# Final row loads and output stores of the second feed-forward stage shared between the SP and ACT queues

A Trainium2 kernel in raw Bass, reviewed for correctness before it was run.

## The reference

~~~python
import numpy as np
import jax
import jax.numpy as jnp
def _softmax(x, axis=-1):
    return jax.nn.softmax(x, axis=axis)
def _gelu(x):
    return jax.nn.gelu(x, approximate=True)
def _silu(x):
    return jax.nn.silu(x)
def _sigmoid(x):
    return jax.nn.sigmoid(x)
def _layernorm(x, axis=-1, eps=1e-05):
    m = jnp.mean(x, axis=axis, keepdims=True)
    v = jnp.var(x, axis=axis, keepdims=True)
    return (x - m) / jnp.sqrt(v + eps)
def _scatter_add(tgt, idx, src, axis=0):
    return tgt.at[idx].add(src)
def _segment_sum(src, seg, n):
    return jax.ops.segment_sum(src, seg, n)
kernel_name = 'mk_macaron_d1_jaxref_r8_c78214'
def setup_inputs(seed: int=0):
    np.random.seed(seed)
    _w = jnp.asarray
    def _L0_attn_setup():
        import jax, jax.numpy as jnp
        import numpy as np
        import math
        DIM = 128
        NUM_HEADS = 8
        HEAD_DIM = DIM // NUM_HEADS // 2
        DEPTH = 6
        LAMBDA_INIT = 0.8 - 0.6 * math.exp(-0.3 * DEPTH)
        EPS = 1e-05
        key = jax.random.key(seed)
        ks = jax.random.split(key, 10)
        B, S = (2, 256)
        x = jax.random.normal(ks[0], (B, S, DIM), dtype=jnp.float32)
        sc = DIM ** (-0.5)
        Wq = jax.random.normal(ks[1], (DIM, DIM), dtype=jnp.float32) * sc
        Wk = jax.random.normal(ks[2], (DIM, DIM), dtype=jnp.float32) * sc
        Wv = jax.random.normal(ks[3], (DIM, DIM), dtype=jnp.float32) * sc
        Wo = jax.random.normal(ks[4], (DIM, DIM), dtype=jnp.float32) * sc
        lq1 = jax.random.normal(ks[5], (HEAD_DIM,), dtype=jnp.float32) * 0.1
        lk1 = jax.random.normal(ks[6], (HEAD_DIM,), dtype=jnp.float32) * 0.1
        lq2 = jax.random.normal(ks[7], (HEAD_DIM,), dtype=jnp.float32) * 0.1
        lk2 = jax.random.normal(ks[8], (HEAD_DIM,), dtype=jnp.float32) * 0.1
        return {'x': x, 'Wq': Wq, 'Wk': Wk, 'Wv': Wv, 'Wo': Wo, 'lq1': lq1, 'lk1': lk1, 'lq2': lq2, 'lk2': lk2}
    _L0_attn_in = _L0_attn_setup()
    def _L0_ffn_setup():
        import jax, jax.numpy as jnp
        import numpy as np
        E = 8
        K = 2
        D = 128
        F = 512
        EPS = 1e-05
        def _layernorm(h, g, b):
            mu = h.mean(axis=-1, keepdims=True)
            var = ((h - mu) ** 2).mean(axis=-1, keepdims=True)
            return (h - mu) * jax.lax.rsqrt(var + EPS) * g[:, None, :] + b[:, None, :]
        key = jax.random.key(seed)
        ks = jax.random.split(key, 8)
        B, S = (2, 256)
        x = jax.random.normal(ks[0], (B, S, D), dtype=jnp.float32)
        Wr = jax.random.normal(ks[1], (D, E), dtype=jnp.float32) / np.sqrt(D)
        br = jnp.zeros((E,), dtype=jnp.float32)
        W1 = jax.random.normal(ks[2], (E, D, F), dtype=jnp.float32) / np.sqrt(D)
        b1 = jnp.zeros((E, F), dtype=jnp.float32)
        g1 = jnp.ones((E, F), dtype=jnp.float32)
        be1 = jnp.zeros((E, F), dtype=jnp.float32)
        W2 = jax.random.normal(ks[3], (E, F, D), dtype=jnp.float32) / np.sqrt(F)
        b2 = jnp.zeros((E, D), dtype=jnp.float32)
        g2 = jnp.ones((E, D), dtype=jnp.float32)
        be2 = jnp.zeros((E, D), dtype=jnp.float32)
        return {'x': x, 'Wr': Wr, 'br': br, 'W1': W1, 'b1': b1, 'g1': g1, 'be1': be1, 'W2': W2, 'b2': b2, 'g2': g2, 'be2': be2}
    _L0_ffn_in = _L0_ffn_setup()
    _d = {'L0_attn_x': _L0_attn_in['x'], 'L0_attn_Wq': _L0_attn_in['Wq'], 'L0_attn_Wk': _L0_attn_in['Wk'], 'L0_attn_Wv': _L0_attn_in['Wv'], 'L0_attn_Wo': _L0_attn_in['Wo'], 'L0_attn_lq1': _L0_attn_in['lq1'], 'L0_attn_lk1': _L0_attn_in['lk1'], 'L0_attn_lq2': _L0_attn_in['lq2'], 'L0_attn_lk2': _L0_attn_in['lk2'], 'L0_ffn_Wr': _L0_ffn_in['Wr'], 'L0_ffn_br': _L0_ffn_in['br'], 'L0_ffn_W1': _L0_ffn_in['W1'], 'L0_ffn_b1': _L0_ffn_in['b1'], 'L0_ffn_g1': _L0_ffn_in['g1'], 'L0_ffn_be1': _L0_ffn_in['be1'], 'L0_ffn_W2': _L0_ffn_in['W2'], 'L0_ffn_b2': _L0_ffn_in['b2'], 'L0_ffn_g2': _L0_ffn_in['g2'], 'L0_ffn_be2': _L0_ffn_in['be2']}
    _x0 = _d['L0_attn_x']
    _d['L0_attn_x'] = jax.random.normal(jax.random.fold_in(jax.random.key(seed), 1), (8, 256, 128), dtype=_x0.dtype)
    del _x0
    return _d
def reference(L0_attn_x, L0_attn_Wq, L0_attn_Wk, L0_attn_Wv, L0_attn_Wo, L0_attn_lq1, L0_attn_lk1, L0_attn_lq2, L0_attn_lk2, L0_ffn_Wr, L0_ffn_br, L0_ffn_W1, L0_ffn_b1, L0_ffn_g1, L0_ffn_be1, L0_ffn_W2, L0_ffn_b2, L0_ffn_g2, L0_ffn_be2):
    def _L0_attn_ref(x, Wq, Wk, Wv, Wo, lq1, lk1, lq2, lk2):
        import jax, jax.numpy as jnp
        import numpy as np
        import math
        DIM = 128
        NUM_HEADS = 8
        HEAD_DIM = DIM // NUM_HEADS // 2
        DEPTH = 6
        LAMBDA_INIT = 0.8 - 0.6 * math.exp(-0.3 * DEPTH)
        EPS = 1e-05
        B, S, D = x.shape
        H, hd = (NUM_HEADS, HEAD_DIM)
        scaling = hd ** (-0.5)
        q = (x @ Wq.T).reshape(B, S, 2 * H, hd).transpose(0, 2, 1, 3) * scaling
        k = (x @ Wk.T).reshape(B, S, 2 * H, hd).transpose(0, 2, 1, 3)
        v = (x @ Wv.T).reshape(B, S, H, 2 * hd).transpose(0, 2, 1, 3)
        scores = jnp.einsum('bhqd,bhkd->bhqk', q, k)
        scores = jnp.nan_to_num(scores)
        causal = jnp.triu(jnp.full((S, S), -jnp.inf, dtype=scores.dtype), 1)
        attn = jax.nn.softmax(scores + causal, axis=-1)
        lam1 = jnp.exp(jnp.sum(lq1 * lk1))
        lam2 = jnp.exp(jnp.sum(lq2 * lk2))
        lam = lam1 - lam2 + LAMBDA_INIT
        attn = attn.reshape(B, H, 2, S, S)
        w = attn[:, :, 0] - lam * attn[:, :, 1]
        o = jnp.einsum('bhqk,bhkd->bhqd', w, v)
        o = o * jax.lax.rsqrt(jnp.mean(o * o, axis=-1, keepdims=True) + EPS)
        o = o * (1.0 - LAMBDA_INIT)
        o = o.transpose(0, 2, 1, 3).reshape(B, S, H * 2 * hd)
        return o @ Wo.T
    def _L0_ffn_ref(x, Wr, br, W1, b1, g1, be1, W2, b2, g2, be2):
        import jax, jax.numpy as jnp
        import numpy as np
        E = 8
        K = 2
        D = 128
        F = 512
        EPS = 1e-05
        def _layernorm(h, g, b):
            mu = h.mean(axis=-1, keepdims=True)
            var = ((h - mu) ** 2).mean(axis=-1, keepdims=True)
            return (h - mu) * jax.lax.rsqrt(var + EPS) * g[:, None, :] + b[:, None, :]
        B, S, _ = x.shape
        xt = x.reshape(-1, D)
        logits = xt @ Wr + br
        p = jax.nn.softmax(logits, axis=-1)
        probs, idx = jax.lax.top_k(p, K)
        probs = probs / probs.sum(axis=-1, keepdims=True)
        h = jnp.einsum('td,edf->etf', xt, W1) + b1[:, None, :]
        h = _layernorm(jax.nn.relu(h), g1, be1)
        y = jnp.einsum('etf,efd->etd', h, W2) + b2[:, None, :]
        y = _layernorm(jax.nn.relu(y), g2, be2)
        gate = (jax.nn.one_hot(idx, E, dtype=x.dtype) * probs[..., None]).sum(axis=1)
        out = jnp.einsum('te,etd->td', gate, y)
        return out.reshape(B, S, D)
    x = L0_attn_x
    x = x + 0.5 * _L0_ffn_ref(_layernorm(x, axis=-1), L0_ffn_Wr, L0_ffn_br, L0_ffn_W1, L0_ffn_b1, L0_ffn_g1, L0_ffn_be1, L0_ffn_W2, L0_ffn_b2, L0_ffn_g2, L0_ffn_be2)
    x = x + _L0_attn_ref(_layernorm(x, axis=-1), L0_attn_Wq, L0_attn_Wk, L0_attn_Wv, L0_attn_Wo, L0_attn_lq1, L0_attn_lk1, L0_attn_lq2, L0_attn_lk2)
    x = x + 0.5 * _L0_ffn_ref(_layernorm(x, axis=-1), L0_ffn_Wr, L0_ffn_br, L0_ffn_W1, L0_ffn_b1, L0_ffn_g1, L0_ffn_be1, L0_ffn_W2, L0_ffn_b2, L0_ffn_g2, L0_ffn_be2)
    return x
_drawn_inputs = setup_inputs
def setup_inputs(seed=0):
    import zlib
    import numpy as np
    out = dict(_drawn_inputs(seed))
    spreads = {'L0_ffn_br': (0.0, 0.1),
     'L0_ffn_b1': (0.0, 0.1),
     'L0_ffn_g1': (1.0, 0.2),
     'L0_ffn_be1': (0.0, 0.1),
     'L0_ffn_b2': (0.0, 0.1),
     'L0_ffn_g2': (1.0, 0.2),
     'L0_ffn_be2': (0.0, 0.1)}
    factors = {'L0_attn_lq1': 3.871, 'L0_attn_lk1': 3.058}
    for name, (base, spread) in spreads.items():
        noise = np.random.default_rng([zlib.crc32(name.encode()), seed]).standard_normal(out[name].shape)
        drawn = base * np.exp(spread * noise) if base else spread * noise
        out[name] = jnp.asarray(drawn.astype(out[name].dtype))
    for name, factor in factors.items():
        out[name] = (out[name] * factor).astype(out[name].dtype)
    return out
~~~

## The kernel before

This version passed the check below.

Parts that the change does not touch are left out, as marked.

~~~python
from contextlib import ExitStack
import math
import concourse.bass as bass
from concourse import mybir
F32 = mybir.dt.float32
BF16 = mybir.dt.bfloat16
I32 = mybir.dt.int32
U32 = mybir.dt.uint32
ALU = mybir.AluOpType
ACT = mybir.ActivationFunctionType
X = mybir.AxisListType.X
P = 128
BATCH, SEQ, DIM = 8, 256, 128
TOK = BATCH * SEQ
TT = TOK // P
NE, TOPK, FF = 8, 2, 512
FC = FF // P
SLOT_TILES = TOPK * TOK // P + NE - 1
PAIRS = (SLOT_TILES + 1) // 2
EPS = 1e-5
BIG = 3.0e38
HEADS, HD, SUB = 8, 8, 16
VD = DIM // HEADS
SLOTS, MAXSLOT = 8, 6
LAMBDA_INIT = 0.8 - 0.6 * math.exp(-0.3 * 6)
GUARD = 2.0 ** 60
A_STEPS, B_STEPS, D_STEPS = 8, 3, 5
PACK = 8
YBASE = TOPK * TT
YRING = 4
ROW = DIM + 1
HALF = TT // 2
NOWHERE = 16384.0
AHEAD = 6
TABLES = (0, 2 * AHEAD, SLOT_TILES)
def experts(eng, eid, n, count):
    v = eng.value_load(eid[0:1, bass.ds(n, 1)], min_val=0, max_val=NE ** PACK - 1)
    return [(v >> (3 * k)) & (NE - 1) for k in range(count)]
class Steps:
    def __init__(self, eng, sem, n=0):
        self.eng, self.sem, self.n = eng, sem, n
    def __call__(self, ins):
        self.begin(ins)
# ... lines 44 to 47 left out
    def settle(self):
        self.eng.wait_ge(self.sem, self.n)
class LoopSteps:
    def __init__(self, eng, sem):
        self.eng, self.sem, self.base, self.n = eng, sem, 0, 0
    def start(self, base, n=0):
        self.base, self.n = base, n
# ... lines 55 to 60 left out
    def settle(self):
        self.eng.wait_ge(self.sem, self.base + self.n)
class RunSteps(LoopSteps):
    def start(self, base, n=0):
        pass
def build(nc, x, Wq, Wk, Wv, Wo, lq1, lk1, lq2, lk2, Wr, br, W1, b1, g1, be1, W2, b2, g2, be2, out, stages=("f1", "at", "f2")):
    with ExitStack() as ctx:
        def sb(name, shape, dt=F32):
            return ctx.enter_context(nc.sbuf_tensor(name, shape, dt))
        def sem(name):
            return ctx.enter_context(nc.semaphore(name))
        banks = ctx.enter_context(nc.psum_tensor("bank", [P, 8, 512], F32))
        bank = [banks[:, i, :] for i in range(8)]
        quad = banks[:, 3:7, :]
        xn_dram = nc.dram_tensor("xn_scratch", [TOK, DIM], F32).ap()
        y_dram = nc.dram_tensor("y_scratch", [YBASE + TOPK * TOK + 40 * P, DIM], F32).ap()
        xr_dram = nc.dram_tensor("xr_scratch", [NE * TOK + (NE - 1) * P, ROW], F32).ap()
        xs = sb("xs", [P, TT, DIM])
        row_buf = [sb(f"row_buf{i}", [P, HALF * TOPK * ROW]) for i in range(2)]
        xn = row_buf[0][:, 0:TT * DIM].rearrange("p (t d) -> p t d", d=DIM)
# ... lines 81 to 205 left out
        s_mask = sem("s_mask")
        s_out = sem("s_out")
        s_diag = sem("s_diag")
        ident16 = sb("ident16", [P, P], BF16)
# ... lines 210 to 221 left out
        amv = sb("amv", [P, 2, 2])
        ave = sb("ave", [P, 2])
        ars = sb("ars", [P, 2])
        axT = sb("axT", [P, 2 * P])
        cmat = hT[:, 0, 1, 0:P]
        qk = hT[:, 0, 0, :].rearrange("p (a u d) -> p a u d", a=2, u=2)
        part = hT[:, 1].bitcast(BF16).rearrange("p j f -> p (j f)")[:, 0:3 * 4 * DIM].rearrange("p (j w e) -> p j w e", j=3, w=2)
        q6 = sb("q6", [P, 2 * SUB, SLOTS, HD], BF16)
        k6 = sb("k6", [P, 2 * SUB, SLOTS, HD], BF16)
        vaug = sb("vaug", [P, 2, 2, HEADS, 32])
        oTs = turned_o[:, 0:2 * 2 * 2 * P].rearrange("p (s a e) -> p s a e", s=2, a=2)
        kT = wide16[:].rearrange("p (u g e) -> p u g e", u=2, g=HEADS)
        qT = wide32[:].bitcast(BF16).rearrange("p (u g e) -> p u g e", u=2, g=HEADS)
        mxT = sb("mxT", [P, 3 * P], BF16)
        sel = sb("sel", [P, HEADS], BF16)
        sel2 = sb("sel2", [P, 2, HEADS])
        mx = sb("mx", [P, 2 * SUB])
        mpart = sb("mpart", [P, 2, P], BF16)
        diag8 = early[:, 0:TT * P].rearrange("p (t k e) -> p t k e", k=TOPK, e=P)
        yk_last = early[:, TT * P:].rearrange("p (t k e) -> p t k e", k=TOPK, e=P)
        prob = early[:].rearrange("p (g s e) -> p g s e", g=HEADS, s=2)
        rsum = sb("rsum", [P, 2, SUB])
        ow = sb("ow", [P, 2, SUB, VD])
        od = sb("od", [P, 2, HEADS, VD])
        osq = turned_o[:, 2 * 2 * 2 * P:].rearrange("p (u a e) -> p u a e", u=2, a=HEADS)
        oms = sb("oms", [P, 2 * HEADS])
        orr = sb("orr", [P, 2 * HEADS])
        vnew = sb("vnew", [P, 2, DIM])
        oT = sb("oT", [P, 2 * P])
        a_names = ("wT wTc lam lame var rs xn xTp xTc proj qkv vc kcopy kTp kTc qTp qTc s smax mparts mTp mTc "
                   "st prob o oTv ot ow msq rms onorm oTp oTc res x2 vaug astep bstep dstep").split()
        A = {n: sem(f"at_{n}") for n in a_names}
        names = {"f1": "xnst oh slotp", "f2": "base pos sc"}
        common = ("mv sd xn xnTp xnTc lgp top gexp picked rankp slot eid "
                  "xg0 xg1 xg2 xg3 xTp xTc h relu bn mv1 sq1 hTp hTc A ya mv2 sq2 yz yf yst0 yst1 "
                  "dest yld0 yld1 pcomb comb lstep gsum gTp gTc be2 be2a")
        sems = {k: {n: sem(f"{k}_{n}") for n in f"{names[k]} {common}".split()} for k in stages if k != "at"}
        block = ctx.enter_context(nc.Block())
        N_IDENT, N_REP, N_EPS, N_MASK, N_CENTER, N_ROWS, NCONST = 1, 2, 3, 5, 6, 12, 16
        NMASK, NBIAS = 18, 10
        ROWS = 16 * 2 * TOPK
        EMPTIED = 16 + 16 * (NE + 1)
        def landed(b):
            return (b // 2 + b % 2) * ROWS
        def first_row(t, k):
            u = TOPK * t + k
            return sems["f1"][f"xg{u}"], 16 * len(range(u, SLOT_TILES, 4)) + 16
        def loads(b):
            ring = (sems["f2"]["yld0"], sems["f2"]["yld1"], sems["f1"]["dest"], s_ld_w2)
            return ring[b % 4], 16 * (b // 4 + 1) + (16 if b % 4 == 3 else 0)
        def moe_sync(sp, S, first):
            if first:
                sp.wait_ge(S["xn"], TT)
                sp.dma_start(xn_dram.rearrange("(p t) d -> p t d", p=P), xn).then_inc(S["xnst"], 16)
            if first:
                for p in range(PAIRS):
                    k = min(2, SLOT_TILES - 2 * p)
                    sp.wait_ge(S["yf"], p + 1)
                    sp.dma_start(y_dram[2 * p * P:(2 * p + k) * P, :].rearrange("(j p) d -> p j d", p=P), yo[:, p % 2, 0:k, :]
                                 ).then_inc(S[f"yst{p % 2}"], 16)
                    if p % 2 == 1 and p // 2 <= NE:
                        empty_rows(sp, sems["f2"], p // 2)
                return
            for d in range(BATCH - 2):
                second_copies(sp, S, d)
            for q in range(2):
                load_tiles(sp, S, q)
            sp.wait_ge(S["yst0"], 16 * PAIRS)
            sp.wait_ge(S["yst1"], 16 * (SLOT_TILES - PAIRS))
            rows_y = y_dram[YBASE:YBASE + TOPK * TOK, :].rearrange("(p a) d -> p a d", p=P)
            for b in LOAD_ORDER:
                loaded, full = loads(b)
                if b >= 4:
                    sp.wait_ge(loaded, full - 16)
                sp.dma_start(yk_last[:, 2 * b:2 * b + 2].rearrange("p t k d -> p (t k) d"), rows_y[:, 4 * b:4 * b + 4, :]).then_inc(loaded, 16)
            for b in STORE_ORDER:
                sp.wait_ge(S["comb"], COMBINED[b])
                sp.dma_start(out[b].rearrange("(u p) d -> p u d", p=P), xs[:, 2 * b:2 * b + 2, :]).then_inc(s_out, 16)
        def load_tiles(sp, S, q):
            a, b = TABLES[q], TABLES[q + 1]
            where = lambda n: sp.value_load(addr[0:1, n:n + 1], min_val=0, max_val=(NE * TT + NE - 2) * P)
            sp.wait_ge(S["slot"], q + 2)
            first = [where(n) for n in range(a, a + 4)]
            sp.wait_ge(*scattered(q))
            for n in range(a, b):
                p = n // 2
                v = first[n - a] if n < a + 4 else where(n)
                if p >= 2:
                    sp.wait_ge(S["xTp"], p - 1)
                    sp.wait_ge(S["dest"], p - 1)
                sp.dma_start(xgw[:, n % 4, :], xr_dram[bass.ds(v, P), :]).then_inc(S[f"xg{n % 4}"], 16)
        SCATTERED_BY = (0, 10, TT)
        def scattered(q):
            semaphore, rows_before = (first_row(0, 0), (sems["f2"]["sc"], 0))[q]
            return semaphore, rows_before + 16 * TOPK * (SCATTERED_BY[q + 1] - SCATTERED_BY[q])
        def empty_rows(sp, S, e):
            sp.wait_ge(S["base"], 2)
            n = TT if e < NE else NE - 1
            sp.dma_start(xr_dram[e * TOK:e * TOK + n * P, :].rearrange("(p c) w -> p (c w)", p=P), row_buf[1][:, 0:n * ROW]
                         ).then_inc(sems["f1"]["xnst"], 16)
        def second_copies(sp, S, d):
            sp.wait_ge(S["xn"], 2 * d + 2)
            sp.wait_ge(sems["f1"]["xnst"], EMPTIED + 16 * d)
            r = rows_of[d // 4][:, 2 * (d % 4):2 * (d % 4) + 2, :, 0:DIM]
            sp.dma_start(r[:, :, 1, :], r[:, :, 0, :]).then_inc(sems["f1"]["xnst"], 16)
        def row_numbers(pool, half):
            return pool.iota(rows_of[half][:, :, :, DIM], pattern=[[TOPK, HALF], [1, TOPK]], base=YBASE + TOPK * HALF * half,
                             channel_multiplier=TOPK * TT, allow_small_or_imprecise_dtypes=True)
        def scatter(pool, S, t):
            pool.wait_ge(S["pos"], 2 * (t // 2) + 2)
            pool.wait_ge(S["xn"], t + 1)
            if t == 0:
                pool.wait_ge(sems["f1"]["xnst"], EMPTIED)
            if t == HALF:
                pool.wait_ge(S["base"], 6)
            for k in range(TOPK):
                if k and t < 12:
                    pool.wait_ge(sems["f1"]["xnst"], EMPTIED + 16 * (t // 2 + 1))
                c = k * TT + t
                pool.indirect_dma_start(out=xr_dram, out_offset=bass.IndirectOffsetOnAxis(ap=slot2[:, c:c + 1], axis=0),
                                        in_=rows_of[t // HALF][:, t % HALF, k, :], in_offset=None
                                        ).then_inc(scattered(sum(t >= n for n in SCATTERED_BY[1:]))[0], 16)
        def moe_gpsimd(pool, S, first):
            if not first:
                tiles = [range(min(2, SLOT_TILES - 2 * p)) for p in range(PAIRS)]
                def numbers(p):
                    for j in tiles[p]:
                        pool.wait_ge(S[f"xg{2 * (p % 2) + j}"], 16 * (p // 2 + 1))
                    for j in tiles[p]:
                        n = 2 * p + j
                        last = pool.tensor_scalar(dest_u[:, n:n + 1], xgw[:, n % 4, DIM:ROW], spare[:, n:n + 1], None, ALU.min)
                    last.then_inc(S["dest"], 1)
                def outgoing(p):
                    pool.wait_ge(S["dest"], p + 1)
                    pool.wait_ge(S["yf"], p + 1)
                    for j in tiles[p]:
                        pool.indirect_dma_start(out=y_dram, out_offset=bass.IndirectOffsetOnAxis(ap=dest_u[:, 2 * p + j:2 * p + j + 1], axis=0),
                                                in_=yo[:, p % 2, j, :], in_offset=None).then_inc(S[f"yst{p % 2}"], 16)
                pool.wait_ge(S["base"], 3)
                numbers(0)
                numbers(1)
                numbers(2)
                numbers(3)
                scatter(pool, S, 12)
                scatter(pool, S, 13)
# ... lines 367 to 382 left out
            def gather(n, u):
                pool.indirect_dma_start(out=xg[:, u, :], out_offset=None, in_=xn_dram,
                                        in_offset=bass.IndirectOffsetOnAxis(ap=slot_u[:, n:n + 1], axis=0)
                                        ).then_inc(S[f"xg{u}"], 16)
            tiles = [range(min(2, SLOT_TILES - 2 * p)) for p in range(PAIRS)]
            for n in range(4):
                gather(n, n)
# ... lines 390 to 393 left out
            F = sems["f2"]
# ... lines 395 to 430 left out
        COUNTED = (4, BATCH - 1)
# ... lines 432 to 558 left out
        def moe_scalar(act, S, first):
# ... lines 560 to 568 left out
                        act.copy(cols[:], bank[6][:, 0:96]).then_inc(s_colc, 1)
                        act.wait_ge(s_cols, 2)
                        act.copy(be2p[:], bank[7][:, 0:DIM]).then_inc(s_colc, 1)
                turned_rows(act, S, 3, first)
                hidden_weights_back(act, range(0, 3))
                act.wait_ge(s_ld_w2, 16)
                w2g = w2c[:].rearrange("p (a d) -> p a d", d=DIM)
                w2v = w2s[:].rearrange("p a c d -> p (a c) d")
                def scaled(h):
                    for a in range(16 * h, 16 * h + 16):
                        last = act.activation(w2g[:, a, :], w2v[:, a, :], ACT.Copy, scale=cols[:, a:a + 1])
                    last.then_inc(s_w2g, 1)
                scaled(0)
                hidden_weights_back(act, range(3, 6))
                scaled(1)
                act.wait_ge(S["top"], 1)
                act.activation(gden[:], mw[:], ACT.Exp).then_inc(S["gexp"], 1)
                act.wait_ge(A["lam"], 1)
                act.activation(lam_e[:], lam_s[:], ACT.Exp).then_inc(A["lame"], 1)
                act.activation(spad, eps_c[:], ACT.Sqrt)
                act.wait_ge(s_const, NCONST)
                own_rows(act, 0)
                hidden_weights_back(act, range(6, 8))
            def gates_turned():
                act.wait_ge(S["gTp"], 1)
                act.copy(gsT[:], gates_bank(first)).then_inc(S["gTc"], 1)
            if first:
                gates_turned()
            copy_xT, relu, copy_hT, sqrt1, sqrt2, finish = scalar_pair(act, S, first)
            def body(n, u, kx=2, kh=2, k=2, lag=True):
                copy_hT(n, u, k)
                if kx:
                    copy_xT(n + 2, u, kx)
                sqrt1(n, u, k)
                if lag:
                    sqrt2(n - 1, 1 - u)
                if kh:
                    relu(n + 1, 1 - u, kh)
                if lag:
                    finish(n - 1, 1 - u)
            if first:
                copy_xT(0, 0)
                own_rows(act, 1)
                def own_b2(h):
                    act.wait_ge(s_b2m, h + 1)
                    act.copy(b2p[:, 512 * h:512 * h + 512], bank[6 + h][:]).then_inc(s_mixed, 1)
                own_b2(0)
                relu(0, 0)
                own_b2(1)
                copy_xT(1, 1)
                own_bias(act, 0, 4)
                body(0, 0, lag=False)
                own_bias(act, 4, 10)
                body(1, 1)
                own_bias(act, 10, 16)
            with act.Fori(1 if first else AHEAD // 2, PAIRS // 2 - 2) as i:
                for u in range(2):
                    body(i * 2 + u, u)
            left = [min(2, max(0, SLOT_TILES - 2 * p)) for p in range(PAIRS + 2)]
            for n in range(PAIRS - 4, PAIRS):
                body(n, n % 2, kx=left[n + 2], kh=left[n + 1], k=left[n])
                if n == PAIRS - 3 and not first:
                    gates_turned()
            sqrt2(PAIRS - 1, (PAIRS - 1) % 2, left[PAIRS - 1])
            finish(PAIRS - 1, (PAIRS - 1) % 2, left[PAIRS - 1])
            if not first:
                gate_diagonals(act, (4, 5, 12, 13))
        def turn_rows(pe, S, g, first):
            pe.wait_ge(S["xn"], 4 * g + 4)
            for j in range(4):
                last = pe.transpose(turn_bank(g)[:, j * P:(j + 1) * P], xn[:, 4 * g + j, :], ident[:])
            last.then_inc(S["xnTp"], 1)
        def logits(pe, S, g, first):
            pe.wait_ge(S["xnTc"], g + 1)
            for j in range(4):
                t = 4 * g + j
                last = pe.matmul(logit_bank(g // 2)[:, t * NE:(t + 1) * NE], turned_slot(g)[:, j, :], wrs[:], start=True, stop=True)
            last.then_inc(S["lgp"], 1)
        def tensor_pair(pe, S):
            x_at, h_at = pair_banks(S)
            def turn_x(m, i, u, k=2):
                if not (isinstance(m, int) and m == 0):
                    pe.wait_ge(S["xTc"], m)
                for j in range(k):
                    pe.wait_ge(S[f"xg{2 * u + j}"], i * 16 + 16)
                    last = pe.transpose(x_at[:, j * P:j * P + P], xg[:, 2 * u + j, :], ident[:])
                last.then_inc(S["xTp"], 1)
            def hidden(m, u, es):
                pe.wait_ge(S["xTc"], m + 1)
                if h_at[0] == h_at[1]:
                    if not (isinstance(m, int) and m == 0):
                        pe.wait_ge(S["relu"], m)
                elif not (isinstance(m, int) and m < 2):
                    pe.wait_ge(S["relu"], m - 1)
                for j, e in enumerate(es):
                    last = pe.matmul(bank[h_at[u] + j][:], xT[:, u, j, :], w1s[:, bass.ds(e * FF, FF)], start=True, stop=True)
                last.then_inc(S["h"], 1)
            def turn_h(n, u, k=2):
                pe.wait_ge(S["relu"], n + 1)
                if not (isinstance(n, int) and n == 0):
                    pe.wait_ge(S["hTc"], n)
                for j in range(k):
                    for c in range(FC):
                        last = pe.transpose(bank[5 + j][:, c * P:c * P + P], hh[:, u, j, c * P:(c + 1) * P], ident[:])
                last.then_inc(S["hTp"], 1)
            def second(n, u, es):
                pe.wait_ge(S["hTc"], n + 1)
                if not (isinstance(n, int) and n < 1):
                    pe.wait_ge(S["ya"], n)
                for j, e in enumerate(es):
                    for c in range(FC):
                        last = pe.matmul(bank[7][:, j * DIM:(j + 1) * DIM], hT[:, u, j, c * P:(c + 1) * P],
                                         w2c[:, bass.ds(e * (FC * DIM) + c * DIM, DIM)], start=(c == 0), stop=(c == FC - 1))
                last.then_inc(S["A"], 1)
            return turn_x, hidden, turn_h, second
        def moe_tensor(pe, S, first):
            def keep_warm(n, bk):
                for _ in range(n):
                    pe.matmul(bank[bk][:], ones16[:], iota_rep[:, 0:64, :].rearrange("p a b -> p (a b)"), start=True, stop=True)
            if first:
                turn_rows(pe, S, 0, first)
                pe.wait_ge(s_ld_w, 16 * 7)
                pe.wait_ge(s_const, N_REP)
                pe.transpose(bank[6][:, 0:96], rows, ident[0:96, 0:96]).then_inc(s_cols, 1)
                pe.matmul(bank[7][:, 0:DIM], rep8[:], be2r[:], start=True, stop=True).then_inc(s_cols, 1)
                pe.wait_ge(s_const, N_ROWS)
                keep_warm(5, 5)
                for g in range(1, 4):
                    turn_rows(pe, S, g, first)
                    logits(pe, S, g - 1, first)
                    if g < 3:
                        keep_warm(3, 5)
                logits(pe, S, 3, first)
                hidden_weights(pe, range(0, 3))
                pe.wait_ge(s_const, NCONST)
# ... lines 704 to 763 left out
            with pe.Fori(1 if first else AHEAD // 2, PAIRS // 2 - 2) as i:
                e = experts(pe, eid, i * 4, 6)
                for u in range(2):
                    body(i * 2 + u, i, u, e[2 * u:])
            left = [min(2, max(0, SLOT_TILES - 2 * p)) for p in range(PAIRS + 2)]
            e = experts(pe, eid, 2 * PAIRS - 8, 7)
            pe.wait_ge(s_be2x, 3)
# ... lines 771 to 783 left out
        def row_stats(dve, S, a, b):
            for t in range(a, b):
                dve.bn_stats(stats[:, t, :], xs[:, t, :]).then_inc(sems["f1"]["lstep"], 1)
            for t in range(a, b):
                dve.wait_ge(sems["f1"]["lstep"], (0 if S is sems["f1"] else TT + 4 * PAIRS) + t + 1)
                dve.bn_aggr(mv[:, t, :], stats[:, t, :]).then_inc(S["mv"], 1)
        def row_norm(dve, S, step, a, b, n):
            dve.wait_ge(S["sd"], n)
            step(dve.reciprocal(rstd[:, a:b], sdev[:, a:b]))
            for t in range(a, b):
                dve.tensor_scalar(xn[:, t, :], xs[:, t, :], mv[:, t, 0:1], rstd[:, t:t + 1],
                                  ALU.subtract, ALU.mult).then_inc(S["xn"], 1)
        def moe_vector(dve, S, step, first):
# ... lines 797 to 858 left out
        def late_norm(dve, S, step, d):
# ... lines 860 to 862 left out
            for t in range(a, b):
                dve.tensor_scalar(rows_of[1][:, t % HALF, :, 0:DIM], xs[:, t, None, :].to_broadcast([P, TOPK, DIM]), mv[:, t, 0:1],
                                  rstd[:, t:t + 1], ALU.subtract, ALU.mult).then_inc(S["xn"], 1)
        def first_routing(dve, S, step):
# ... lines 867 to 929 left out
        def vector_pair(dve, S, steps):
            ls = steps(dve, S["lstep"])
            PER, BEFORE = 4, TT if S is sems["f1"] else 0
# ... lines 933 to 948 left out
                dve.wait_ge(S["sq1"], m + 1)
                ls(dve.reciprocal(r1[:, u, 0:k], sd1[:, u, 0:k]))
                dve.wait_ge(S["A"], m + 1)
                for j, e in enumerate(es):
                    last = dve.scalar_tensor_tensor(yy[:, u, j, :], bank[7][:, j * DIM:(j + 1) * DIM], r1[:, u, j:j + 1],
                                                    b2p[:, bass.ds(e * DIM, DIM)], ALU.mult, ALU.add)
                last.then_inc(S["ya"], 1)
            def y_stats(m, u, k):
                dve.wait_ge(S["ya"], m + 1)
                ls(dve.tensor_scalar(yy[:, u, 0:k, :], yy[:, u, 0:k, :], 0.0, None, ALU.max))
                for j in range(k):
                    last = dve.bn_stats(st2[:, u, j, :], yy[:, u, j, :])
                ls(last)
                dve.memset(hold[:, 1:2], 0.0)
                for j in range(k):
                    last = dve.bn_aggr(mv2[:, u, j, :], st2[:, u, j, :])
                last.then_inc(S["mv2"], 1)
            def y_norm(m, u, es):
                k = len(es)
                ls.start(m * PER + BEFORE, 3)
                dve.wait_ge(S["sq2"], m + 1)
                if not (isinstance(m, int) and m < 2):
                    dve.wait_ge(S["yf"], m - 1)
                ls.begin(dve.reciprocal(r2[:, u, 0:k], sd2[:, u, 0:k]))
                for j, e in enumerate(es):
                    last = dve.scalar_tensor_tensor(yz[:, u, j, :], yy[:, u, j, :], mv2[:, u, j, 0:1], g2b[:, bass.ds(e * DIM, DIM)],
                                                    ALU.subtract, ALU.mult)
                last.then_inc(S["yz"], 1)
            def y_part(m, u, es):
                y_sums(m, u, es)
                y_stats(m, u, len(es))
            return stats1, moments1, y_sums, y_stats, y_part, y_norm
        def expert_loop_vector(dve, S, step, first):
            stats1, moments1, y_sums, y_stats, y_part, y_norm = vector_pair(dve, S, LoopSteps)
            def body(n, u, es=None, k=2, kh=2):
                moments1(n, u, k)
                if es is not None:
                    y_part(n - 1, 1 - u, es)
                    y_norm(n - 1, 1 - u, es)
                if kh:
                    stats1(n + 1, 1 - u, kh)
            left = [min(2, max(0, SLOT_TILES - 2 * p)) for p in range(PAIRS + 2)]
            if first:
                stats1(0, 0)
                e = experts(dve, eid, 0, 2)
                body(0, 0)
                body(1, 1, e)
            with dve.Fori(1 if first else AHEAD // 2, PAIRS // 2 - 2) as i:
                e = experts(dve, eid, i * 4 - 2, 4)
                for u in range(2):
                    body(i * 2 + u, u, e[2 * u:2 * u + 2])
            if not first:
                gates(dve, S, step)
            e = experts(dve, eid, 2 * PAIRS - 10, 8)
            for n in range(PAIRS - 4, PAIRS):
                body(n, n % 2, e[2 * (n - PAIRS + 4):2 * (n - PAIRS + 4) + 2], k=left[n], kh=left[n + 1])
            e = experts(dve, eid, SLOT_TILES - 1, 1)
            y_part(PAIRS - 1, (PAIRS - 1) % 2, e)
            y_norm(PAIRS - 1, (PAIRS - 1) % 2, e)
            for q in range(4) if first else (0, 2):
                dve.wait_ge(S["be2"], q + 1)
                x4 = xs[:, 4 * q:4 * q + 4, :]
                dve.tensor_tensor(x4, x4, bank[BE2_BANKS[q]][:].rearrange("p (t d) -> p t d", t=4), ALU.add).then_inc(S["be2a"], 1)
            if not first:
                gate_diagonals(dve, (6, 7, 14, 15))
        PE_BATCHES = (2, 3, 6, 7)
        COMBINED = (4, 8, 13, 13, 12, 17, 18, 18)
        LOAD_ORDER, STORE_ORDER = (0, 2, 1, 3, 4, 6, 5, 7), (0, 1, 4, 2, 3, 5, 6, 7)
        def diag_at(t):
            return t // 8 * 4 + t % 4
        def gates_bank(first):
            return bank[5 if first else 1][:, 0:P]
        def gate_diagonals(eng, tiles):
            eng.wait_ge(sems["f2"]["gsum"], 1)
            for t in tiles:
                for k in range(TOPK):
                    g = gate[:, k, t:t + 1]
                    if eng is nc.scalar:
                        last = eng.activation(diag8[:, diag_at(t), k, :], ident[:], ACT.Copy, scale=g)
                    else:
                        last = eng.tensor_scalar(diag8[:, diag_at(t), k, :], ident[:], g, None, ALU.mult)
            last.then_inc(s_diag, 1)
        def combine_tensor(pe, S):
            pe.wait_ge(s_diag, 2)
            for b in PE_BATCHES:
                pe.wait_ge(*loads(b))
                for t in (2 * b, 2 * b + 1):
                    for k in range(TOPK):
                        last = pe.matmul(bank[BE2_BANKS[t // 4]][:, (t % 4) * DIM:(t % 4 + 1) * DIM], diag8[:, diag_at(t), k, :], yk_last[:, t, k, :],
                                         start=False, stop=(k == TOPK - 1), skip_group_check=True)
                last.then_inc(S["pcomb"], 1)
        def combine_vector(dve, S):
            def weigh_rows(b, done):
                dve.wait_ge(*loads(b))
                for k in range(TOPK):
                    for t in (2 * b, 2 * b + 1):
                        if k:
                            dve.wait_ge(S["comb"], done + 1 + t % 2)
                        dve.scalar_tensor_tensor(xs[:, t, :], yk_last[:, t, k, :], gate[:, k, t:t + 1], xs[:, t, :], ALU.mult, ALU.add
                                                 ).then_inc(S["comb"], 1)
            def add_products(a, b, done):
                dve.wait_ge(S["pcomb"], done)
                x = xs[:, 2 * a:2 * b + 2, :]
                dve.tensor_tensor(x, x, bank[BE2_BANKS[a // 2]][:].rearrange("p (t d) -> p t d", d=DIM), ALU.add
                                  ).then_inc(S["comb"], 1)
            dve.wait_ge(S["be2a"], 2)
            weigh_rows(0, 0)
            weigh_rows(1, 4)
            weigh_rows(4, 8)
            add_products(2, 3, 2)
            weigh_rows(5, 13)
            add_products(6, 7, 4)
        def turns(eng, turn):
            for t in range(BATCH + 2):
                turn(t, t % 2)
        def stages_of(t):
            return [not isinstance(t, int) or 0 <= t - k < BATCH for k in range(4)]
        def att_gpsimd(pool, S):
            def rows(b, ks):
                if ks[0] == 0 and b >= 3:
                    pool.wait_ge(S[f"yld{b % 2}"], landed(b) - ROWS)
                if ks[0] == 0 and b >= YRING:
                    pool.wait_ge(S["comb"], b - YRING + 1)
                if ks[0] == 1:
                    pool.wait_ge(S[f"yld{b % 2}"], landed(b) - ROWS // 2)
                for k in ks:
                    for t in (2 * b, 2 * b + 1):
                        c = k * TT + t
                        pool.indirect_dma_start(out=yk4[:, t % (2 * YRING), k, :], out_offset=None, in_=y_dram[0:SLOT_TILES * P, :],
                                                in_offset=bass.IndirectOffsetOnAxis(ap=posi[:, c:c + 1], axis=0)
                                                ).then_inc(first_row(t, k)[0] if b == 0 else S[f"yld{b % 2}"], 16)
            def combine(b):
                hold_pool(S[f"yld{b % 2}"], landed(b))
                y = yk4[:, 2 * (b % YRING):2 * (b % YRING) + 2, :, :]
                pool.tensor_tensor(y, y, gate[:, :, 2 * b:2 * b + 2].rearrange("p k t -> p t k")[:, :, :, None].to_broadcast([P, 2, TOPK, DIM]),
# ... lines 1084 to 1086 left out
                hold_pool(S["pcomb"], b * 2 + 2)
                x2 = xs[:, 2 * b:2 * b + 2, :]
                pool.tensor_tensor(x2, x2, ysum[:], ALU.add).then_inc(S["comb"], 1)
            def hold_pool(semaphore, n):
                pool.wait_ge(semaphore, n)
                pool.tensor_tensor(gpad[:, 1:2], eps_c[0:1, :], eps_c[0:1, :], ALU.add)
            F = sems["f2"]
            def batch_norm(d):
# ... lines 1095 to 1100 left out
                for t in range(a, b):
                    pool.tensor_scalar(rows_of[t // HALF][:, t % HALF, 0, 0:DIM], xs[:, t, :], mv[:, t, 0:1], rstd[:, t:t + 1],
                                       ALU.subtract, ALU.mult).then_inc(F["xn"], 1)
            pool.wait_ge(S["yst0"], 8 * PAIRS)
            pool.wait_ge(S["yst1"], 8 * PAIRS)
            rows(0, (0, 1))
            for t in range(BATCH + 3):
                A_, B_, C_, D_ = stages_of(t)
# ... lines 1109 to 1144 left out
        SCATTERED = ({7: (2,), 8: (5,), 9: (8,), 10: (11,)}, {6: (0, 1), 7: (3, 4), 8: (6, 7), 9: (9, 10)})
        def att_scalar(act):
# ... lines 1147 to 1151 left out
            F = sems["f2"]
# ... lines 1153 to 1162 left out
            def turn(t, par):
                A_, B_, C_, D_ = stages_of(t)
# ... lines 1165 to 1303 left out
        def att_tensor(pe):
# ... lines 1305 to 1307 left out
            F = sems["f2"]
# ... lines 1309 to 1321 left out
            def turn(t, par):
                A_, B_, C_, D_ = stages_of(t)
# ... lines 1324 to 1514 left out
        def att_vector(dve, step):
            a_step, b_step, d_step = (LoopSteps(dve, A[n]) for n in ("astep", "bstep", "dstep"))
            def early_combine(b):
                S = sems["f1"]
                if b:
                    dve.wait_ge(S["yld1"], landed(1))
                for k in range(TOPK):
                    for t in range(2 * b, 2 * b + 2):
                        if b == 0:
                            dve.wait_ge(*first_row(t, k))
                        if k:
                            dve.wait_ge(S["pcomb"], t + 1)
                        last = dve.scalar_tensor_tensor(xs[:, t, :], yk4[:, t, k, :], gate[:, k, t:t + 1], xs[:, t, :], ALU.mult, ALU.add)
                        if k == 0:
                            last.then_inc(S["pcomb"], 1)
                last.then_inc(S["comb"], 1)
            F = sems["f2"]
            dve.wait_ge(sems["f1"]["be2a"], 4)
            early_combine(0)
            def statistics(a):
                for u in range(2):
                    dve.bn_stats(ast[:, u, :], xs[:, bass.ds(a * 2 + u, 1), :]).then_inc(A["astep"], 1)
                    a_step.n += 1
                dve.wait_ge(A["astep"], a_step.base + a_step.n)
# ... lines 1539 to 1544 left out
            def norm(a):
                dve.wait_ge(A["rs"], a + 1)
                for u in range(2):
                    last = dve.tensor_scalar(axn[:, u, :], xs[:, bass.ds(a * 2 + u, 1), :].rearrange("p a e -> p (a e)"),
                                             amv[:, u, 0:1], ars[:, u:u + 1], ALU.subtract, ALU.mult)
                last.then_inc(A["xn"], 1)
# ... lines 1551 to 1614 left out
            def residual(d, at=bank[7]):
                dve.wait_ge(A["res"], d + 1)
                x2 = xs[:, bass.ds(d * 2, 2), :]
                dve.tensor_tensor(x2, x2, at[:, 2 * P:4 * P].rearrange("p (a e) -> p a e", e=DIM), ALU.add).then_inc(A["x2"], 1)
            def turn(t, par):
                A_, B_, C_, D_ = stages_of(t)
# ... lines 1621 to 1624 left out
                if A_:
                    dve.wait_ge(sems["f1"]["comb"], t + 1)
                    statistics(t)
                routed = t - 4 if t >= 4 else None
# ... lines 1629 to 1786 left out
        def _(sp):
            sp.dma_start(xs[:], x.rearrange("b (u p) d -> p (b u) d", p=P)).then_inc(s_ld_x, 16)
            sp.dma_start(wrs[:], Wr).then_inc(s_ld_w, 16)
            sp.dma_start(rows[0:32, :], g1.rearrange("a (c p) -> (a c) p", p=P)).then_inc(s_ld_w, 16)
# ... lines 1791 to 1800 left out
            for k in sems:
                moe_sync(sp, sems[k], k == list(sems)[0])
            sp.wait_ge(s_out, 16 * BATCH)
        @block.gpsimd
        def _(pool):
# ... lines 1806 to 1868 left out
            att_gpsimd(pool, sems["f1"])
            moe_gpsimd(pool, sems["f2"], False)
        @block.scalar
        def _(act):
# ... lines 1873 to 1883 left out
        def _(dve):
# ... lines 1885 to 1887 left out
            att_vector(dve, step)
            moe_vector(dve, sems["f2"], step, False)
            combine_vector(dve, sems["f2"])
_INS = ['L0_attn_x', 'L0_attn_Wq', 'L0_attn_Wk', 'L0_attn_Wv', 'L0_attn_Wo', 'L0_attn_lq1', 'L0_attn_lk1',
        'L0_attn_lq2', 'L0_attn_lk2', 'L0_ffn_Wr', 'L0_ffn_br', 'L0_ffn_W1', 'L0_ffn_b1', 'L0_ffn_g1',
        'L0_ffn_be1', 'L0_ffn_W2', 'L0_ffn_b2', 'L0_ffn_g2', 'L0_ffn_be2']
STAGES = ("f1", "at", "f2")
def kernel(**inputs):
# ... lines 1896 to 1901 left out
    for name in _INS:
        a = _np.ascontiguousarray(inputs[name])
        arrays[f"in_{name}_dram"] = a
        args.append(nc.dram_tensor(f"in_{name}_dram", a.shape, _mybir.dt.from_np(a.dtype), kind="ExternalInput").ap())
    args.append(nc.dram_tensor("out_0_dram", (BATCH, SEQ, DIM), F32, kind="ExternalOutput").ap())
# ... lines 1907 to 1910 left out
~~~

## The change

The last part of the kernel reads the scattered expert rows back from `y_dram`, lets DVE and PE combine them into `xs`, and stores the eight output batches. The change takes this sequence out of `moe_sync` into two helpers, `last_rows` and `last_stores`, that run on any issuing engine. SP handles the batches that DVE weighs (`VECTOR_BATCHES`). ACT, idle after its gate diagonals, handles the batches that PE multiplies (`PE_BATCHES`), so the issue time and the in-order waits of the two halves overlap.

~~~diff
--- before.py
+++ after.py
@@ -285,19 +285,24 @@
             for d in range(BATCH - 2):
                 second_copies(sp, S, d)
             for q in range(2):
                 load_tiles(sp, S, q)
-            sp.wait_ge(S["yst0"], 16 * PAIRS)
-            sp.wait_ge(S["yst1"], 16 * (SLOT_TILES - PAIRS))
+            last_rows(sp, VECTOR_BATCHES)
+            last_stores(sp, VECTOR_BATCHES)
+        def last_rows(eng, batches):
+            S = sems["f2"]
+            eng.wait_ge(S["yst0"], 16 * PAIRS)
+            eng.wait_ge(S["yst1"], 16 * (SLOT_TILES - PAIRS))
             rows_y = y_dram[YBASE:YBASE + TOPK * TOK, :].rearrange("(p a) d -> p a d", p=P)
-            for b in LOAD_ORDER:
+            for b in batches:
                 loaded, full = loads(b)
                 if b >= 4:
-                    sp.wait_ge(loaded, full - 16)
-                sp.dma_start(yk_last[:, 2 * b:2 * b + 2].rearrange("p t k d -> p (t k) d"), rows_y[:, 4 * b:4 * b + 4, :]).then_inc(loaded, 16)
-            for b in STORE_ORDER:
-                sp.wait_ge(S["comb"], COMBINED[b])
-                sp.dma_start(out[b].rearrange("(u p) d -> p u d", p=P), xs[:, 2 * b:2 * b + 2, :]).then_inc(s_out, 16)
+                    eng.wait_ge(loaded, full - 16)
+                eng.dma_start(yk_last[:, 2 * b:2 * b + 2].rearrange("p t k d -> p (t k) d"), rows_y[:, 4 * b:4 * b + 4, :]).then_inc(loaded, 16)
+        def last_stores(eng, batches):
+            for b in batches:
+                eng.wait_ge(sems["f2"]["comb"], COMBINED[b])
+                eng.dma_start(out[b].rearrange("(u p) d -> p u d", p=P), xs[:, 2 * b:2 * b + 2, :]).then_inc(s_out, 16)
         def load_tiles(sp, S, q):
             a, b = TABLES[q], TABLES[q + 1]
             where = lambda n: sp.value_load(addr[0:1, n:n + 1], min_val=0, max_val=(NE * TT + NE - 2) * P)
             sp.wait_ge(S["slot"], q + 2)
@@ -632,8 +637,10 @@
             sqrt2(PAIRS - 1, (PAIRS - 1) % 2, left[PAIRS - 1])
             finish(PAIRS - 1, (PAIRS - 1) % 2, left[PAIRS - 1])
             if not first:
                 gate_diagonals(act, (4, 5, 12, 13))
+                last_rows(act, PE_BATCHES)
+                last_stores(act, PE_BATCHES)
         def turn_rows(pe, S, g, first):
             pe.wait_ge(S["xn"], 4 * g + 4)
             for j in range(4):
                 last = pe.transpose(turn_bank(g)[:, j * P:(j + 1) * P], xn[:, 4 * g + j, :], ident[:])
@@ -1012,9 +1019,9 @@
             if not first:
                 gate_diagonals(dve, (6, 7, 14, 15))
         PE_BATCHES = (2, 3, 6, 7)
         COMBINED = (4, 8, 13, 13, 12, 17, 18, 18)
-        LOAD_ORDER, STORE_ORDER = (0, 2, 1, 3, 4, 6, 5, 7), (0, 1, 4, 2, 3, 5, 6, 7)
+        VECTOR_BATCHES = (0, 1, 4, 5)
         def diag_at(t):
             return t // 8 * 4 + t % 4
         def gates_bank(first):
             return bank[5 if first else 1][:, 0:P]
~~~

## The check

The check is the build for the chip, then a run in the instruction-level simulator with its race detector on. The run must end, and the outputs must be finite and agree with the reference within bounds. The ways it can end:

A. it passes
B. a data race: two accesses to the same memory (SBUF, PSUM or DRAM) that nothing orders, a PSUM bank conflict among them
C. a semaphore race: a wait that different increments can meet, or an increment or clear that is not ordered with a wait and can change what the wait sees
D. deadlock or hang: instructions wait on each other for ever, whether the build finds the cycle, the simulator stops, or the run times out
E. NaN or inf turns up in an output or on the way
F. wrong values: finite, but they differ from the reference by more than the check allows
G. a read of memory that was never written or still holds another tile's data, or an access out of bounds
H. the build refuses the kernel: no space, an operand or instruction that the hardware rules do not allow, or a check of the builder such as low-precision accumulation
I. the chip stops the program with an error

## The review, before the run

**Load semaphores.** `loads(b)` maps each batch to one of four semaphores.
- SP now owns b=0 (`yld0`, 16), b=1 (`yld1`, 16), b=4 (`yld0`, 32) and b=5 (`yld1`, 32).
- ACT owns b=2 (`f1.dest`, 16), b=3 (`s_ld_w2`, 32), b=6 (`f1.dest`, 32) and b=7 (`s_ld_w2`, 48).

The late loads feed no load semaphore from both queues. The guard `eng.wait_ge(loaded, full - 16)` for b >= 4 always names a load issued earlier on the same queue, so it can be met. It also keeps a second load's partial increments from satisfying a wait meant for the first. `s_ld_w2` starts from the W2 load's 16, and ACT itself waited for that in the first stage (`act.wait_ge(s_ld_w2, 16)`).

**Consumers.** `weigh_rows` waits for loads 0, 1, 4, 5 and `combine_tensor` for 2, 3, 6, 7, with unchanged values. Each consumer therefore meets exactly one queue's loads.

**Source rows.** With `SLOT_TILES` = 39 and `PAIRS` = 20, the even pairs scatter 20 tiles, so `yst0` ends at 320 = 16 * `PAIRS`. The odd pairs scatter 19 tiles, so `yst1` ends at 304 = 16 * (39 - 20). Both queues run both waits inside `last_rows`, so ACT also reads `y_dram` only after every scatter has landed. These are full totals, so no subset of the scatters can satisfy them.

**`yk_last` over `early`.** It shares storage with `prob` from the attention stage. ACT's own engine may have written those bytes, and an ACT-issued DMA is not ordered behind ACT engine writes by program order alone. The `yst` waits close this: the last `outgoing` follows `yf`, which follows the expert pipeline and everything before it. SP relied on the same chain before the change. `diag8` is `early[:, 0:TT*P]` and `yk_last` starts at `TT*P`. ACT's diagonal writes and its loads therefore touch different bytes.

**Stores.** The `comb` increments are 4, 8 and 12 for batches 0, 1 and 4, then 13 after `add_products(2, 3, 2)`, 17 after batch 5, and 18 after `add_products(6, 7, 4)`. SP waits 4, 8, 12, 17 and ACT waits 13, 13, 18, 18, both ascending. `COMBINED` still matches, and each wait covers DVE's last write of the stored `xs` tiles. The `out[b]` ranges are disjoint.

**`s_out`.** This is the one semaphore that both queues now increment while in flight together. The visible wait is SP's `sp.wait_ge(s_out, 16 * BATCH)` = 128, and eight stores give exactly 128. It passes only when all have landed, including ACT's four, so ACT needs no wait of its own.

**Deadlock.** ACT blocks on the full `yst` totals only after `finish(PAIRS - 1, ...)` and its `s_diag` increment. Pool's last scatter needs `yf` 20, which rests on that finish. PE needs `s_diag` 2, from ACT's and DVE's diagonals, both independent of the new waits. ACT's first store needs `comb` 13, which needs `pcomb` 2, which needs ACT's loads 2 and 3. Those are issued before the store, because `last_rows` precedes `last_stores`. SP's load 4 needs only load 0, so DVE reaches 12 without ACT.

**Build.** `PE_BATCHES`, `COMBINED` and `VECTOR_BATCHES` are closure names bound before the block bodies run. The two batch lists partition 0 to 7. A plain fp32 copy from ACT is an ordinary HWDGE DMA, as the Trainium skill's page "DMA: Bandwidth & Descriptors" allows. The access patterns are the old ones. A leftover use of `LOAD_ORDER` or `STORE_ORDER` in the omitted lines would break the build, but none is visible.

**Numerics.** The arithmetic and its order are unchanged.

**Least trust.** The ACT-issued writes into `early` deserve the least, because the `prob` code and the end of the scalar block are not shown. Next is `s_out` fed by two queues.

A 0.93, B 0.025, C 0.015, D 0.01, E 0.002, F 0.005, G 0.003, H 0.008, I 0.002

Forecast: A

## The result

The version passed the check. It also gave the right result on a Trainium2 chip.

## Which parts matter

Each of these was run through the same check:

- the change without its part at lines 636 to 636 (from `def turn_rows(pe, S, g, first):`) of the kernel before: deadlocked ("DeadlockException: Deadlock detected! / simulate(): machine quiescent with 46 timeline(s) still parked — deadlock: /   core 0 I-7098: parked on DeviceAcquire { device: Engine { engine: PE, component: WAIT_STAGE }, role: OTHER, parts: DeviceParts { mask: 65535, mode: 0 } }")

## Why

The change keeps every count of the old sequence and moves four loads and four stores to another queue. It holds because each load of a batch b >= 4 is issued only after its queue has waited for the earlier load on the same semaphore (`eng.wait_ge(loaded, full - 16)`), and because each queue repeats the waits that protect the shared data.

**The part left out.** Without the calls `last_rows(act, PE_BATCHES)` and `last_stores(act, PE_BATCHES)` the run deadlocks, and the tool names an instruction parked on the PE engine's `WAIT_STAGE`. The text does not say which wait it is; the printed code gives the reading below.

- PE is the waiter. In `combine_tensor` it passes `pe.wait_ge(s_diag, 2)`, and at the first batch, b=2, reaches `pe.wait_ge(*loads(b))` for the f1 `dest` semaphore at 16. The holder is ACT's load of batch 2, which comes after `gate_diagonals(act, (4, 5, 12, 13))` and is now absent.
- DVE finishes `weigh_rows` for 0, 1 and 4, so `comb` is 12. It then stops in `add_products(2, 3, 2)` on `pcomb` 2, which PE has not raised.
- SP issues loads 0, 1, 4, 5 and stores 0, 1, 4, then waits for `comb` 17.

So ACT's half is the only source of those four loads, and the full version supplies it.

**Order on ACT.** `last_rows` stands before `last_stores`. The first store waits for `comb` 13, which needs `pcomb` 2, which needs loads 2 and 3. With the two calls exchanged, ACT would wait at the store while its own later loads were what PE needed. Not run.

**Source rows.** `SLOT_TILES` is 39 and `PAIRS` is 20, so even pairs scatter 20 tiles and odd pairs 19. The waits `16 * PAIRS` = 320 and `16 * (SLOT_TILES - PAIRS)` = 304 are the full totals of `yst0` and `yst1`. They moved into `last_rows`, so ACT makes them too. Had they stayed on SP only, nothing printed would order ACT's reads of `y_dram` after Pool's scatters. Not run.

**Load semaphores.** The lists (0, 1, 4, 5) and (2, 3, 6, 7) follow the four-way ring in `loads`. SP raises `yld0` and `yld1`; ACT raises f1 `dest` and, above the 16 of the earlier W2 load, `s_ld_w2`. Batch b and batch b − 4 stay on one queue, so `eng.wait_ge(loaded, full - 16)` names a load issued earlier by the same engine.

**Stores.** `comb` reaches 4, 8, 12, 13, 17 and 18. SP waits for 4, 8, 12, 17 and ACT for 13, 13, 18, 18, so neither list steps back. Both queues raise `s_out`, and SP's `sp.wait_ge(s_out, 16 * BATCH)` asks for 128. That is exactly eight stores of 16, so a partial mixture cannot meet it. A threshold between 0 and 128 could be met by increments of different stores. Not run.

**Shared storage.** `diag8` ends where `yk_last` begins, at `TT * P` of `early`. `prob` covers all of `early`. The chain from its last access to ACT's loads runs through `yf` and `yst`, partly in lines left out. The pass with the race detector on supports it, but no run isolates it.

The evidence does not settle whether each wait is individually necessary, nor whether the split is faster.

## On a chip

The version also gave the right result on a Trainium2 chip, so the pass is not only the simulator's. One thing that a simulator pass alone does not show is the completion order on the chip. The Trainium skill's page "DMA: Bandwidth & Descriptors" says that only the full count shows the data landed, and by the code the final waits on the row scatters, the loads and `s_out` all ask for full counts.

## The review in hindsight

The review was right. The step that decided it is the deadlock paragraph: "Those are issued before the store, because `last_rows` precedes `last_stores`", together with the finding that each consumer meets exactly one queue's loads. The run without ACT's two calls agrees with the first chain: with loads 2, 3, 6 and 7 gone, the machine stops with an instruction parked on PE's wait stage.

The counts of 320, 304 and 128 were worked from the constants and needed no run. The review gave its least trust to ACT-issued writes into `early`, whose earlier users are in lines left out, and to `s_out` raised by two queues. `s_out` is closed by a full-count wait in the printed code; `early` rests on the full-count `yst` waits and on a chain that is partly in lines left out. Neither failed. No real flaw shows.

## What to carry to other kernels

When a sequence of DMAs is split between two issuing queues, check that the batch lists together name every transfer once; here, leaving out one queue's half deadlocked the kernel. Repeat on the new queue the waits that guarded the moved transfers, counting those that the old queue had passed earlier, or find what else orders them, and check that on each queue the loads a consumer needs to reach a count come before the wait for that count. For a completion semaphore that both queues raise while in flight together, wait only for the full total: the Trainium skill's page "DMA: Bandwidth & Descriptors" says an intermediate value does not tell which bytes have landed.
